# Two-layer LoRA kernel: adapter-A gather and high/low split per batch group, with the start-up loads and engine order rearranged

A Trainium2 kernel in raw Bass, reviewed for correctness before it was run.

## The reference

~~~python
import numpy as np
import jax
import jax.numpy as jnp
def _softmax(x, axis=-1):
    return jax.nn.softmax(x, axis=axis)
def _gelu(x):
    return jax.nn.gelu(x, approximate=True)
def _silu(x):
    return jax.nn.silu(x)
def _sigmoid(x):
    return jax.nn.sigmoid(x)
def _layernorm(x, axis=-1, eps=1e-05):
    m = jnp.mean(x, axis=axis, keepdims=True)
    v = jnp.var(x, axis=axis, keepdims=True)
    return (x - m) / jnp.sqrt(v + eps)
def _scatter_add(tgt, idx, src, axis=0):
    return tgt.at[idx].add(src)
def _segment_sum(src, seg, n):
    return jax.ops.segment_sum(src, seg, n)
kernel_name = 'mk_cond_resid_d2_seqx_r8_bca9c8'
def setup_inputs(seed: int=0):
    np.random.seed(seed)
    _w = jnp.asarray
    def _rec_inputs():
        import jax
        import jax.numpy as jnp
        _rk = jax.random.key(seed)
        x = -0.000125 + 0.9999 * jax.random.normal(jax.random.fold_in(_rk, 1), (64, 32, 512), jnp.float32)
        _lenS = 32 - jax.random.randint(jax.random.fold_in(_rk, 7), (64,), 0, max(1, 32 // 4) + 1, jnp.int32)
        _lenS2 = 32 - jax.random.randint(jax.random.fold_in(_rk, 8), (64,), 0, max(1, 32 // 4) + 1, jnp.int32)
        itok_B_6_15 = jax.random.randint(jax.random.fold_in(_rk, 11), (64,), 6, 16, jnp.int32)
        itok_B_0_23 = jax.random.randint(jax.random.fold_in(_rk, 12), (64,), 0, 24, jnp.int32)
        return (x, itok_B_6_15, itok_B_0_23)
    x, itok_B_6_15, itok_B_0_23 = _rec_inputs()
    def _L0_cond_setup():
        import jax, jax.numpy as jnp
        import numpy as np
        B, S, D_IN, D_OUT = (4, 256, 512, 512)
        RANK, MAX_LORAS = (16, 32)
        key = jax.random.key(seed)
        ks = jax.random.split(key, 6)
        x = jax.random.normal(ks[0], (B, S, D_IN), dtype=jnp.float32)
        adapter_ids = jax.random.randint(ks[1], (B,), 0, MAX_LORAS)
        base_weight = jax.random.normal(ks[2], (D_OUT, D_IN), dtype=jnp.float32) * D_IN ** (-0.5)
        base_bias = jax.random.normal(ks[3], (D_OUT,), dtype=jnp.float32) * 0.01
        lora_A_w = jax.random.normal(ks[4], (MAX_LORAS, RANK, D_IN), dtype=jnp.float32) * D_IN ** (-0.5)
        lora_B_w = jax.random.normal(ks[5], (MAX_LORAS, D_OUT, RANK), dtype=jnp.float32) * RANK ** (-0.5)
        return {'x': x, 'adapter_ids': adapter_ids, 'base_weight': base_weight, 'base_bias': base_bias, 'lora_A_w': lora_A_w, 'lora_B_w': lora_B_w}
    _L0_cond_all = _L0_cond_setup()
    _L0_cond_in = {k: v for k, v in _L0_cond_all.items() if k in ('base_weight', 'base_bias', 'lora_A_w', 'lora_B_w')}
    del _L0_cond_all
    def _L1_cond_setup():
        import jax, jax.numpy as jnp
        import numpy as np
        R = 16
        ALPHA = 32
        SCALING = ALPHA / R
        SLOTS = 32
        IN_F = 512
        OUT_F = 512
        B, T = (8, 128)
        key = jax.random.key(seed)
        k1, k2, k3, k4, k5, k6 = jax.random.split(key, 6)
        x = jax.random.normal(k1, (B, T, IN_F), dtype=jnp.float32)
        adapter_mapping = jax.random.randint(k2, (B,), 0, SLOTS, dtype=jnp.int32)
        W = jax.random.normal(k3, (OUT_F, IN_F), dtype=jnp.float32) * 0.02
        b = jax.random.normal(k4, (OUT_F,), dtype=jnp.float32) * 0.02
        lora_As = jax.random.normal(k5, (SLOTS, IN_F, R), dtype=jnp.float32) * 0.02
        lora_Bs = jax.random.normal(k6, (SLOTS, R, OUT_F), dtype=jnp.float32) * 0.02
        return {'x': x, 'adapter_mapping': adapter_mapping, 'W': W, 'b': b, 'lora_As': lora_As, 'lora_Bs': lora_Bs}
    _L1_cond_all = _L1_cond_setup()
    _L1_cond_in = {k: v for k, v in _L1_cond_all.items() if k in ('W', 'b', 'lora_As', 'lora_Bs')}
    del _L1_cond_all
    return {'x': x, 'itok_B_6_15': itok_B_6_15, 'itok_B_0_23': itok_B_0_23, 'L0_cond_base_weight': _L0_cond_in['base_weight'], 'L0_cond_base_bias': _L0_cond_in['base_bias'], 'L0_cond_lora_A_w': _L0_cond_in['lora_A_w'], 'L0_cond_lora_B_w': _L0_cond_in['lora_B_w'], 'L1_cond_W': _L1_cond_in['W'], 'L1_cond_b': _L1_cond_in['b'], 'L1_cond_lora_As': _L1_cond_in['lora_As'], 'L1_cond_lora_Bs': _L1_cond_in['lora_Bs']}
def reference(x, itok_B_6_15, itok_B_0_23, L0_cond_base_weight, L0_cond_base_bias, L0_cond_lora_A_w, L0_cond_lora_B_w, L1_cond_W, L1_cond_b, L1_cond_lora_As, L1_cond_lora_Bs):
    import jax
    import jax.numpy as jnp
    def _L0_cond_ref(x, adapter_ids, base_weight, base_bias, lora_A_w, lora_B_w):
        import jax, jax.numpy as jnp
        import numpy as np
        B, S, D_IN, D_OUT = (4, 256, 512, 512)
        RANK, MAX_LORAS = (16, 32)
        result = jnp.einsum('bsd,od->bso', x, base_weight) + base_bias
        A = lora_A_w[adapter_ids]
        Bw = lora_B_w[adapter_ids]
        h = jnp.einsum('bsd,brd->bsr', x, A)
        lora_out = jnp.einsum('bsr,bor->bso', h, Bw)
        result = result + lora_out
        return result.astype(x.dtype)
    def _L1_cond_ref(x, adapter_mapping, W, b, lora_As, lora_Bs):
        import jax, jax.numpy as jnp
        import numpy as np
        R = 16
        ALPHA = 32
        SCALING = ALPHA / R
        SLOTS = 32
        IN_F = 512
        OUT_F = 512
        B, T = (8, 128)
        base_out = jnp.einsum('bti,oi->bto', x, W) + b
        A = lora_As[adapter_mapping]
        Bm = lora_Bs[adapter_mapping]
        lora_h = jnp.einsum('bti,bir->btr', x, A)
        lora_out = jnp.einsum('btr,bro->bto', lora_h, Bm)
        return base_out + lora_out * SCALING
    x = x + _L0_cond_ref(x, itok_B_6_15, L0_cond_base_weight, L0_cond_base_bias, L0_cond_lora_A_w, L0_cond_lora_B_w)
    x = x + _L1_cond_ref(x, itok_B_0_23, L1_cond_W, L1_cond_b, L1_cond_lora_As, L1_cond_lora_Bs)
    return x
_drawn_inputs = setup_inputs
def setup_inputs(seed=0):
    import zlib
    import numpy as np
    out = dict(_drawn_inputs(seed))
    spreads = {}
    factors = {'L0_cond_base_bias': 8.0, 'L1_cond_b': 6.394}
    for name, (base, spread) in spreads.items():
        noise = np.random.default_rng([zlib.crc32(name.encode()), seed]).standard_normal(out[name].shape)
        drawn = base * np.exp(spread * noise) if base else spread * noise
        out[name] = jnp.asarray(drawn.astype(out[name].dtype))
    for name, factor in factors.items():
        out[name] = (out[name] * factor).astype(out[name].dtype)
    return out
~~~

## The kernel before

This version passed the check below.

~~~python
from contextlib import ExitStack
import concourse.bass as bass
from concourse import mybir
F32 = mybir.dt.float32
F32R = mybir.dt.float32r
I32 = mybir.dt.int32
U32 = mybir.dt.uint32
ALU = mybir.AluOpType
P = 128
BATCHES, SEQ, FEATURES = 64, 32, 512
ADAPTERS, RANK = 32, 16
TOKENS = BATCHES * SEQ
SLICES = FEATURES // P
CHUNK = 512
CHUNKS = TOKENS // CHUNK
GROUP_BATCHES = P // RANK
GROUP = GROUP_BATCHES * SEQ
GROUPS = CHUNK // GROUP
CHUNK_BATCHES = CHUNK // SEQ
QUADS = 2
QUAD_BATCHES = GROUP_BATCHES // QUADS
QUAD_ROWS = QUAD_BATCHES * RANK
QUAD = QUAD_BATCHES * SEQ
CHUNK_QUADS = GROUPS * QUADS
LAYERS = 2
LORA_SCALE = (1.0, 2.0)
SP_SLICES, POOL_SLICES = (0, 1), (2, 3)
LORA_LAG = 2
H_STEPS = 4
DMA = 16
HI, LO = 0, 1
PASSES = ((HI, HI), (HI, LO), (LO, HI))
def lora_layers_kernel(nc, xT, ids, ids_by_row, w, bias, lora_a, lora_b, outT):
    with ExitStack() as ctx:
        def sb(name, shape, dt=F32):
            return ctx.enter_context(nc.sbuf_tensor(name, shape, dt))
        def psum(name, shape):
            return ctx.enter_context(nc.psum_tensor(name, shape, F32))
        def sem(name):
            return ctx.enter_context(nc.semaphore(name))
        def pair(make, name, *args):
            return [make(f"{name}{n}", *args) for n in range(2)]
        def parts(name, shape):
            return [[sb(f"{name}{n}_{part}", shape, F32R) for part in ("hi", "lo")] for n in range(2)]
        x = sb("x_all", [P, SLICES, TOKENS])
        x_parts = pair(sb, "x_parts", [P, 2, SLICES, CHUNK], F32R)
        w_raw = pair(sb, "w_raw", [P, SLICES, FEATURES])
        w_parts = parts("w", [P, SLICES, SLICES, P])
        bias_sb = sb("bias_sb", [P, LAYERS * SLICES])
        a_raw = pair(sb, "a_raw", [P, CHUNK_BATCHES, SLICES, RANK])
        a_parts = pair(sb, "a_parts", [P, SLICES, CHUNK_QUADS, 2, QUAD_ROWS], F32R)
        b_raw = pair(sb, "b_raw", [P, CHUNKS * GROUPS, FEATURES])
        b_parts = parts("b", [P, GROUPS, FEATURES])
        h_other = sb("h_other", [P, GROUPS, 2, QUAD])
        h_both = sb("h_both", [P, GROUPS, 2, QUAD])
        h_sum = sb("h_sum", [P, GROUPS, QUAD])
        h_masked = sb("h_masked", [P, GROUPS, QUAD])
        h_parts = [sb(f"h_{part}", [P, GROUPS, GROUP], F32R) for part in ("hi", "lo")]
        own_in_group = sb("own_in_group", [P, GROUP_BATCHES, SEQ])
        own_batch = sb("own_batch", [P, QUAD_BATCHES, SEQ])
        ids_sb = sb("ids_sb", [1, LAYERS * BATCHES], I32)
        ids_row_sb = sb("ids_row_sb", [P, LAYERS * CHUNKS * GROUPS], I32)
        partition = sb("partition", [P, 1], I32)
        rank_row = sb("rank_row", [P, 1], I32)
        rank_row_f = sb("rank_row_f", [P, 1])
        b_index = sb("b_index", [P, LAYERS * CHUNKS * GROUPS], U32)
        out_bank = [psum(f"out_bank{m}", [P, CHUNK]) for m in range(SLICES)]
        h_bank = [psum(f"h_bank{g}", [P, QUADS, 2, QUAD]) for g in range(GROUPS)]
        ids_landed = sem("ids_landed")
        ids_row_landed = sem("ids_row_landed")
        bias_landed = sem("bias_landed")
        w0_landed = [sem(f"w0_landed{k}") for k in range(SLICES)]
        w1_landed = sem("w1_landed")
        x0_landed = [sem(f"x0_landed{k}") for k in range(SLICES)]
        x1_landed = sem("x_chunk1_landed")
        x_rest_landed = sem("x_rest_landed")
        a_landed = pair(sem, "a_landed")
        b_landed = [sem(f"b_landed_phase{q}") for q in range(3)]
        b_rest_landed = sem("b_rest_landed")
        stored = sem("stored")
        index_steps = sem("index_steps")
        mask_steps = sem("mask_steps")
        w_hi = pair(sem, "w_hi")
        w_lo = pair(sem, "w_lo")
        x_hi = pair(sem, "x_hi")
        x_lo = pair(sem, "x_lo")
        a_hi = pair(sem, "a_hi")
        a_lo = pair(sem, "a_lo")
        b_hi = pair(sem, "b_hi")
        b_lo = pair(sem, "b_lo")
        h_moved = sem("h_moved")
        h_steps = sem("h_steps")
        h_hi = sem("h_hi")
        h_lo = sem("h_lo")
        h_zero = sem("h_zero")
        bank_evicted = sem("bank_evicted")
        h_ready = sem("h_ready")
        bank_ready = sem("bank_ready")
        xT_v = xT.rearrange("(p k) t -> p k t", k=SLICES)
        outT_v = outT.rearrange("(p k) t -> p k t", k=SLICES)
        w_v = [v.rearrange("(p k) m q -> p k (m q)", k=SLICES) for v in w]
        def chunk_of(c):
            return bass.ds(c * CHUNK, CHUNK)
        def f32(ap):
            return ap.bitcast(F32)
        def a_part(s, part):
            return a_parts[s][:, :, :, part, :]
        def a_quads(s):
            return a_raw[s][:].rearrange("p b k r -> p k b r")
        def quad_rows(u):
            return slice(u * QUAD_ROWS, (u + 1) * QUAD_ROWS)
        block = ctx.enter_context(nc.Block())
        @block.sync
        def _(sp):
            for k in SP_SLICES:
                sp.dma_start(w_raw[0][:, k, :], w_v[0][:, k, :]).then_inc(w0_landed[k], DMA)
                sp.dma_start(x[:, k, 0:CHUNK], xT_v[:, k, 0:CHUNK]).then_inc(x0_landed[k], DMA)
                if k == 0:
                    sp.dma_start(ids_sb[:], ids).then_inc(ids_landed, DMA)
            sp.wait_ge(ids_landed, DMA)
            id_regs = [sp.alloc_register(f"adapter_id{b}") for b in range(CHUNK_BATCHES)]
            def gather_a(s, n, c):
                sp.load(id_regs, ids_sb[0:1, bass.ds(n * BATCHES + c * CHUNK_BATCHES, CHUNK_BATCHES)])
                for b in range(CHUNK_BATCHES):
                    adapter = sp.snap(id_regs[b], min_val=0, max_val=ADAPTERS - 1)
                    sp.dma_start(a_raw[s][:, b, :, :].rearrange("p k r -> p (k r)"),
                                 lora_a[n][bass.ds(adapter, 1)].rearrange("a p e -> (a p) e")
                                 ).then_inc(a_landed[s], DMA)
            gather_a(0, 0, 0)
            gather_a(1, 0, 1)
            with sp.Fori(0, CHUNKS - 2) as j:
                sp.wait_ge(a_lo[0], j + 1)
                gather_a(0, 1, j)
                sp.wait_ge(a_lo[1], j + 1)
                gather_a(1, 0, j + 2)
            sp.wait_ge(a_lo[0], CHUNKS - 1)
            gather_a(0, 1, CHUNKS - 2)
            sp.wait_ge(a_lo[1], CHUNKS - 1)
            gather_a(1, 1, CHUNKS - 1)
        @block.gpsimd
        def _(pool):
            pool.iota(partition[:], pattern=[[0, 1]], base=0, channel_multiplier=1).then_inc(index_steps, 1)
            pool.dma_start(ids_row_sb[:], ids_by_row).then_inc(ids_row_landed, DMA)
            pool.memset(own_in_group[:], 1.0).then_inc(mask_steps, 1)
            for k in POOL_SLICES:
                pool.dma_start(w_raw[0][:, k, :], w_v[0][:, k, :]).then_inc(w0_landed[k], DMA)
                pool.dma_start(x[:, k, 0:CHUNK], xT_v[:, k, 0:CHUNK]).then_inc(x0_landed[k], DMA)
            pool.wait_ge(index_steps, 4)
            def gather_b(n, g, landed):
                col = n * CHUNKS * GROUPS + g
                pool.indirect_dma_start(
                    out=b_raw[n][:, g, :], out_offset=None, in_=lora_b[n],
                    in_offset=bass.IndirectOffsetOnAxis(ap=b_index[:, col:col + 1], axis=0),
                ).then_inc(landed, DMA)
            def load_chunk(c, landed):
                pool.dma_start(x[:, :, c * CHUNK:(c + 1) * CHUNK],
                               xT_v[:, :, c * CHUNK:(c + 1) * CHUNK]).then_inc(landed, DMA)
            for g in range(GROUPS):
                gather_b(0, g, b_landed[0])
            pool.wait_ge(mask_steps, 1)
            pool.affine_select(out=own_in_group[:], in_=own_in_group[:], compare_op=ALU.is_ge, fill=0.0,
                               base=0, pattern=[[-RANK, GROUP_BATCHES], [0, SEQ]],
                               channel_multiplier=1).then_inc(mask_steps, 1)
            pool.wait_ge(mask_steps, 2)
            pool.affine_select(out=own_in_group[:], in_=own_in_group[:], compare_op=ALU.is_ge, fill=0.0,
                               base=RANK - 1, pattern=[[RANK, GROUP_BATCHES], [0, SEQ]],
                               channel_multiplier=-1).then_inc(mask_steps, 1)
            pool.dma_start(bias_sb[:], bias).then_inc(bias_landed, DMA)
            pool.wait_ge(x0_landed[SLICES - 1], DMA)
            load_chunk(1, x1_landed)
            for g in range(GROUPS, 2 * GROUPS):
                gather_b(0, g, b_landed[1])
            pool.wait_ge(a_landed[0], DMA * CHUNK_BATCHES)
            pool.dma_start(w_raw[1][:], w_v[1]).then_inc(w1_landed, DMA)
            for g in range(GROUPS):
                gather_b(1, g, b_landed[2])
            def b_low(s, n, c, phases_of_set):
                pool.wait_ge(b_hi[s], phases_of_set + 1)
                pool.tensor_tensor(b_parts[s][LO][:], b_raw[n][:, bass.ds(c * GROUPS, GROUPS), :],
                                   f32(b_parts[s][HI][:]), ALU.subtract).then_inc(b_lo[s], 1)
            def low_parts(s, n, c, phases_of_set):
                pool.wait_ge(a_hi[s], phases_of_set + 1)
                pool.tensor_tensor(a_part(s, LO), a_quads(s), f32(a_part(s, HI)), ALU.subtract
                                   ).then_inc(a_lo[s], 1)
                b_low(s, n, c, phases_of_set)
            b_low(1, 0, 1, 0)
            for c in range(2, CHUNKS):
                load_chunk(c, x_rest_landed)
                for g in range(c * GROUPS, (c + 1) * GROUPS):
                    gather_b(0, g, b_rest_landed)
            for g in range(GROUPS, CHUNKS * GROUPS):
                gather_b(1, g, b_rest_landed)
            with pool.Fori(0, CHUNKS - 2) as j:
                low_parts(0, 1, j, j + 1)
                low_parts(1, 0, j + 2, j + 1)
            low_parts(0, 1, CHUNKS - 2, CHUNKS - 1)
            low_parts(1, 1, CHUNKS - 1, CHUNKS - 1)
        @block.scalar
        def _(act):
            act.wait_ge(index_steps, 2)
            nc.scalar.copy(rank_row_f[:], rank_row[:]).then_inc(index_steps, 1)
            def x_high(s, c, k):
                nc.scalar.copy(x_parts[s][:, HI, k, :], x[:, k, chunk_of(c)]).then_inc(x_hi[s], 1)
            def a_high(s):
                nc.scalar.copy(a_part(s, HI), a_quads(s)).then_inc(a_hi[s], 1)
            def b_high(s, n, c):
                nc.scalar.copy(b_parts[s][HI][:], b_raw[n][:, bass.ds(c * GROUPS, GROUPS), :]
                               ).then_inc(b_hi[s], 1)
            def h_move(q):
                for g in range(GROUPS):
                    act.wait_ge(h_ready, GROUPS * q + g + 1)
                    for u in range(QUADS):
                        nc.scalar.copy(h_other[quad_rows(u), g, :, :],
                                       h_bank[g][quad_rows(1 - u), u, :, :]).then_inc(h_moved, 1)
            def h_high(q):
                for g in range(GROUPS):
                    act.wait_ge(h_steps, H_STEPS * (GROUPS * q + g + 1))
                    for u in range(QUADS):
                        nc.scalar.copy(h_parts[HI][quad_rows(u), g, u * QUAD:(u + 1) * QUAD],
                                       h_masked[quad_rows(u), g, :]).then_inc(h_hi, 1)
            def phase(s, n, c, q, phases_of_set):
                act.wait_ge(bank_ready, SLICES * (q - 1))
                for k in range(SLICES):
                    x_high(s, c, k)
                h_move(q - 1)
                act.wait_ge(a_landed[s], DMA * CHUNK_BATCHES * (phases_of_set + 1))
                a_high(s)
                b_high(s, n, c)
                h_high(q - 1)
            def store(c, q):
                for m in range(SLICES):
                    act.wait_ge(bank_evicted, SLICES * q + m + 1)
                    act.dma_start(outT_v[:, m, chunk_of(c)], x[:, m, chunk_of(c)]).then_inc(stored, DMA)
            for k in range(SLICES):
                act.wait_ge(x0_landed[k], DMA)
                x_high(0, 0, k)
            act.wait_ge(b_landed[0], DMA * GROUPS)
            b_high(0, 0, 0)
            act.wait_ge(a_landed[0], DMA * CHUNK_BATCHES)
            a_high(0)
            act.wait_ge(x1_landed, DMA)
            for k in range(SLICES):
                x_high(1, 1, k)
            h_move(0)
            h_high(0)
            act.wait_ge(b_landed[1], DMA * GROUPS)
            b_high(1, 0, 1)
            act.wait_ge(a_landed[1], DMA * CHUNK_BATCHES)
            a_high(1)
            act.wait_ge(w1_landed, DMA)
            for k in range(SLICES):
                nc.scalar.copy(w_parts[1][HI][:, k, :, :], w_raw[1][:, k, :]).then_inc(w_hi[1], 1)
            act.wait_ge(b_landed[2], DMA * GROUPS)
            def phase_l1(j):
                act.wait_ge(bank_evicted, SLICES * (2 * j + 1))
                phase(0, 1, j, 2 * j + 2, j + 1)
            phase_l1(0)
            act.wait_ge(x_rest_landed, DMA * (CHUNKS - 2))
            act.wait_ge(b_rest_landed, DMA * GROUPS * (LAYERS * CHUNKS - 3))
            with act.Fori(0, CHUNKS - 2) as j:
                phase(1, 0, j + 2, 2 * j + 3, j + 1)
                store(j, 2 * j + 2)
                phase_l1(j + 1)
            act.wait_ge(bank_evicted, SLICES * (2 * CHUNKS - 2))
            phase(1, 1, CHUNKS - 1, 2 * CHUNKS - 1, CHUNKS - 1)
            store(CHUNKS - 2, 2 * CHUNKS - 2)
            h_move(2 * CHUNKS - 1)
            h_high(2 * CHUNKS - 1)
            store(CHUNKS - 1, 2 * CHUNKS - 1)
            act.wait_ge(stored, DMA * SLICES * CHUNKS)
        @block.vector
        def _(dve):
            for part in (HI, LO):
                dve.memset(f32(h_parts[part][:]), 0.0).then_inc(h_zero, 1)
            dve.wait_ge(index_steps, 1)
            dve.tensor_scalar(rank_row[:], partition[:], RANK - 1, None, ALU.bitwise_and
                              ).then_inc(index_steps, 1)
            dve.wait_ge(index_steps, 3)
            dve.wait_ge(ids_row_landed, DMA)
            dve.tensor_scalar(b_index[:], ids_row_sb[:], float(RANK), rank_row_f[:, 0:1], ALU.mult, ALU.add
                              ).then_inc(index_steps, 1)
            def w_low(n, k):
                dve.wait_ge(w_hi[n], k + 1)
                dve.tensor_tensor(w_parts[n][LO][:, k, :, :].rearrange("p m q -> p (m q)"),
                                  w_raw[n][:, k, :],
                                  f32(w_parts[n][HI][:, k, :, :]).rearrange("p m q -> p (m q)"),
                                  ALU.subtract).then_inc(w_lo[n], 1)
            def x_low(s, c, phases_of_set):
                for k in range(SLICES):
                    dve.wait_ge(x_hi[s], SLICES * phases_of_set + k + 1)
                    dve.tensor_tensor(x_parts[s][:, LO, k, :], x[:, k, chunk_of(c)],
                                      f32(x_parts[s][:, HI, k, :]), ALU.subtract).then_inc(x_lo[s], 1)
            def mask_and_low(n, q):
                for g in range(GROUPS):
                    before = H_STEPS * (GROUPS * q + g)
                    dve.wait_ge(h_moved, QUADS * (GROUPS * q + g + 1))
                    for u in range(QUADS):
                        dve.tensor_tensor(h_both[quad_rows(u), g, :, :], h_bank[g][quad_rows(u), u, :, :],
                                          h_other[quad_rows(u), g, :, :], ALU.add).then_inc(h_steps, 1)
                    dve.wait_ge(h_steps, before + 2)
                    dve.tensor_tensor(h_sum[:, g, :], h_both[:, g, HI, :], h_both[:, g, LO, :], ALU.add
                                      ).then_inc(h_steps, 1)
                    dve.wait_ge(h_steps, before + 3)
                    dve.scalar_tensor_tensor(
                        out=h_masked[:, g, :], in0=h_sum[:, g, :], scalar=LORA_SCALE[n],
                        in1=own_batch[:].rearrange("p b s -> p (b s)"), op0=ALU.mult, op1=ALU.mult,
                    ).then_inc(h_steps, 1)
                for g in range(GROUPS):
                    for u in range(QUADS):
                        dve.wait_ge(h_hi, QUADS * (GROUPS * q + g) + u + 1)
                        block_of = (quad_rows(u), g, slice(u * QUAD, (u + 1) * QUAD))
                        dve.tensor_tensor(h_parts[LO][block_of], h_masked[quad_rows(u), g, :],
                                          f32(h_parts[HI][block_of]), ALU.subtract).then_inc(h_lo, 1)
            def evict(n, c, q):
                for m in range(SLICES):
                    dve.wait_ge(bank_ready, SLICES * q + m + 1)
                    col = n * SLICES + m
                    dve.scalar_tensor_tensor(
                        out=x[:, m, chunk_of(c)], in0=out_bank[m][:], scalar=bias_sb[:, col:col + 1],
                        in1=x[:, m, chunk_of(c)], op0=ALU.add, op1=ALU.add).then_inc(bank_evicted, 1)
            for k in range(SLICES):
                dve.wait_ge(w0_landed[k], DMA)
                dve.tensor_copy(w_parts[0][HI][:, k, :, :].rearrange("p m q -> p (m q)"), w_raw[0][:, k, :]
                                ).then_inc(w_hi[0], 1)
                w_low(0, k)
                dve.wait_ge(x_hi[0], k + 1)
                dve.tensor_tensor(x_parts[0][:, LO, k, :], x[:, k, 0:CHUNK],
                                  f32(x_parts[0][:, HI, k, :]), ALU.subtract).then_inc(x_lo[0], 1)
            dve.wait_ge(b_hi[0], 1)
            dve.tensor_tensor(b_parts[0][LO][:], b_raw[0][:, 0:GROUPS, :], f32(b_parts[0][HI][:]),
                              ALU.subtract).then_inc(b_lo[0], 1)
            dve.wait_ge(a_hi[0], 1)
            dve.tensor_tensor(a_part(0, LO), a_quads(0), f32(a_part(0, HI)), ALU.subtract
                              ).then_inc(a_lo[0], 1)
            dve.wait_ge(mask_steps, 3)
            dve.tensor_tensor(own_batch[:], own_in_group[:, 0:QUAD_BATCHES, :],
                              own_in_group[:, QUAD_BATCHES:, :], ALU.add).then_inc(mask_steps, 1)
            dve.wait_ge(mask_steps, 4)
            dve.wait_ge(bias_landed, DMA)
            x_low(1, 1, 0)
            mask_and_low(0, 0)
            dve.wait_ge(a_hi[1], 1)
            dve.tensor_tensor(a_part(1, LO), a_quads(1), f32(a_part(1, HI)), ALU.subtract
                              ).then_inc(a_lo[1], 1)
            evict(0, 0, 0)
            for k in range(SLICES):
                w_low(1, k)
            x_low(0, 0, 1)
            mask_and_low(0, 1)
            evict(0, 1, 1)
            with dve.Fori(0, CHUNKS - 2) as j:
                x_low(1, j + 2, j + 1)
                mask_and_low(1, 2 * j + 2)
                evict(1, j, 2 * j + 2)
                x_low(0, j + 1, j + 2)
                mask_and_low(0, 2 * j + 3)
                evict(0, j + 2, 2 * j + 3)
            x_low(1, CHUNKS - 1, CHUNKS - 1)
            mask_and_low(1, 2 * CHUNKS - 2)
            evict(1, CHUNKS - 2, 2 * CHUNKS - 2)
            mask_and_low(1, 2 * CHUNKS - 1)
            evict(1, CHUNKS - 1, 2 * CHUNKS - 1)
        @block.tensor
        def _(pe):
            def base(s, n, m, k, part_of_w, part_of_x, first):
                return nc.tensor.matmul(out_bank[m][:], w_parts[n][part_of_w][:, k, m, :],
                                        x_parts[s][:, part_of_x, k, :], start=first, stop=False)
            def lora_down(s, g):
                for u in range(QUADS):
                    quad = g * QUADS + u
                    for k in range(SLICES):
                        last = nc.tensor.matmul(
                            h_bank[g][:, u, :, :], a_parts[s][:, k, quad, :, :].rearrange("p a c -> p (a c)"),
                            x_parts[s][:, :, k, quad * QUAD:(quad + 1) * QUAD],
                            start=(k == 0), stop=(k == SLICES - 1))
                last.then_inc(h_ready, 1)
            def lora_up(s, m, g):
                for i, (part_of_b, part_of_h) in enumerate(PASSES):
                    last = nc.tensor.matmul(
                        out_bank[m][:, g * GROUP:(g + 1) * GROUP],
                        b_parts[s][part_of_b][:, g, m * P:(m + 1) * P], h_parts[part_of_h][:, g, :],
                        start=False, stop=(g == GROUPS - 1 and i == len(PASSES) - 1))
                return last
            def finish_bank(s, m):
                for g in range(GROUPS):
                    last = lora_up(s, m, g)
                last.then_inc(bank_ready, 1)
            def phase(s, n, q, phases_of_set):
                pe.wait_ge(x_lo[s], SLICES * (phases_of_set + 1))
                for m in range(SLICES):
                    pe.wait_ge(bank_evicted, SLICES * (q - 1) + m + 1)
                    for k in range(SLICES):
                        for i, (part_of_w, part_of_x) in enumerate(PASSES):
                            base(s, n, m, k, part_of_w, part_of_x, k == 0 and i == 0)
                    if m == 0:
                        pe.wait_ge(a_lo[s], phases_of_set + 1)
                        pe.wait_ge(h_steps, H_STEPS * GROUPS * q)
                        for g in range(GROUPS):
                            lora_down(s, g)
                    if m == LORA_LAG:
                        pe.wait_ge(b_lo[s], phases_of_set + 1)
                        pe.wait_ge(h_lo, QUADS * GROUPS * (q + 1))
                        for done in range(m):
                            finish_bank(s, done)
                    if m >= LORA_LAG:
                        finish_bank(s, m)
            for k in range(SLICES):
                pe.wait_ge(w_hi[0], k + 1)
                pe.wait_ge(x_hi[0], k + 1)
                for m in range(SLICES):
                    base(0, 0, m, k, HI, HI, k == 0)
                if k == SLICES - 1:
                    break
                pe.wait_ge(w_lo[0], k + 1)
                for m in range(SLICES):
                    base(0, 0, m, k, LO, HI, False)
                pe.wait_ge(x_lo[0], k + 1)
                for m in range(SLICES):
                    base(0, 0, m, k, HI, LO, False)
            pe.wait_ge(x_lo[0], SLICES)
            pe.wait_ge(a_lo[0], 1)
            for g in range(GROUPS):
                lora_down(0, g)
            pe.wait_ge(w_lo[0], SLICES)
            for part_of_w, part_of_x in PASSES[1:]:
                for m in range(SLICES):
                    base(0, 0, m, SLICES - 1, part_of_w, part_of_x, False)
            pe.wait_ge(b_lo[0], 1)
            for g in range(GROUPS):
                pe.wait_ge(h_lo, QUADS * (g + 1))
                for m in range(SLICES):
                    last = lora_up(0, m, g)
                    if g == GROUPS - 1:
                        last.then_inc(bank_ready, 1)
            with pe.Fori(0, CHUNKS - 1) as j:
                phase(1, 0, 2 * j + 1, j)
                pe.wait_ge(w_lo[1], SLICES)
                phase(0, 1, 2 * j + 2, j + 1)
            phase(1, 1, 2 * CHUNKS - 1, CHUNKS - 1)
def kernel(x, itok_B_6_15, itok_B_0_23, L0_cond_base_weight, L0_cond_base_bias, L0_cond_lora_A_w,
           L0_cond_lora_B_w, L1_cond_W, L1_cond_b, L1_cond_lora_As, L1_cond_lora_Bs):
    import numpy as np
    import concourse.bacc as bacc
    from concourse.bass_utils import run_bass_kernel_spmd
    def arr(a):
        return np.ascontiguousarray(np.asarray(a))
    def feature_slices(a):
        a = np.asarray(a)
        return arr(a.reshape(a.shape[:-1] + (P, SLICES)).swapaxes(-1, -2))
    ids = np.stack([np.asarray(itok_B_6_15), np.asarray(itok_B_0_23)])
    by_row = np.repeat(ids.reshape(LAYERS, CHUNKS * GROUPS, GROUP_BATCHES).transpose(2, 0, 1), RANK, axis=0)
    ins = {
        "in_xT": arr(np.asarray(x).reshape(TOKENS, FEATURES).T),
        "in_ids": arr(ids.reshape(1, LAYERS * BATCHES)),
        "in_ids_by_row": arr(by_row.reshape(P, LAYERS * CHUNKS * GROUPS)),
        "in_w0": feature_slices(np.asarray(L0_cond_base_weight).T),
        "in_w1": feature_slices(np.asarray(L1_cond_W).T),
        "in_bias": arr(np.concatenate([np.asarray(L0_cond_base_bias).reshape(P, SLICES),
                                       np.asarray(L1_cond_b).reshape(P, SLICES)], axis=1)),
        "in_a0": arr(np.asarray(L0_cond_lora_A_w).transpose(0, 2, 1)).reshape(ADAPTERS, P, SLICES * RANK),
        "in_a1": arr(L1_cond_lora_As).reshape(ADAPTERS, P, SLICES * RANK),
        "in_b0": feature_slices(np.asarray(L0_cond_lora_B_w).transpose(0, 2, 1)).reshape(
            ADAPTERS * RANK, FEATURES),
        "in_b1": feature_slices(L1_cond_lora_Bs).reshape(ADAPTERS * RANK, FEATURES),
    }
    nc = bacc.Bacc("TRN2", target_bir_lowering=False, num_devices=1)
    t = {name: nc.dram_tensor(name, a.shape, mybir.dt.from_np(a.dtype), kind="ExternalInput").ap()
         for name, a in ins.items()}
    out = nc.dram_tensor("out_yT", (FEATURES, TOKENS), F32, kind="ExternalOutput").ap()
    lora_layers_kernel(nc, t["in_xT"], t["in_ids"], t["in_ids_by_row"], (t["in_w0"], t["in_w1"]),
                       t["in_bias"], (t["in_a0"], t["in_a1"]), (t["in_b0"], t["in_b1"]), out)
    r = run_bass_kernel_spmd(nc, [ins], core_ids=[0])
    return arr(r.results[0]["out_yT"].T).reshape(BATCHES, SEQ, FEATURES)
~~~

## The change

The change shortens the start of the pipeline. The adapter-A matrices of a chunk are now split into high and low parts one group of eight batches at a time, so the down-projection of group 0 can start while group 1 is still arriving; the first gather of each buffer set gets its own semaphore per group. The loads of x chunks 1 and 2 are issued earlier, and the scalar and vector queues are reordered so that each step sits near the time its data lands. The arithmetic is unchanged.

~~~diff
--- before.py
+++ after.py
@@ -73,8 +73,9 @@
         w1_landed = sem("w1_landed")
         x0_landed = [sem(f"x0_landed{k}") for k in range(SLICES)]
         x1_landed = sem("x_chunk1_landed")
         x_rest_landed = sem("x_rest_landed")
+        a_first_landed = [[sem(f"a_landed_phase{q}_group{g}") for g in range(GROUPS)] for q in range(2)]
         a_landed = pair(sem, "a_landed")
         b_landed = [sem(f"b_landed_phase{q}") for q in range(3)]
         b_rest_landed = sem("b_rest_landed")
         stored = sem("stored")
@@ -102,12 +103,12 @@
         def chunk_of(c):
             return bass.ds(c * CHUNK, CHUNK)
         def f32(ap):
             return ap.bitcast(F32)
-        def a_part(s, part):
-            return a_parts[s][:, :, :, part, :]
-        def a_quads(s):
-            return a_raw[s][:].rearrange("p b k r -> p k b r")
+        def a_part(s, part, g):
+            return a_parts[s][:, :, g * QUADS:(g + 1) * QUADS, part, :]
+        def a_whole(s, g):
+            return a_raw[s][:, g * GROUP_BATCHES:(g + 1) * GROUP_BATCHES].rearrange("p b k r -> p k b r")
         def quad_rows(u):
             return slice(u * QUAD_ROWS, (u + 1) * QUAD_ROWS)
         block = ctx.enter_context(nc.Block())
         @block.sync
@@ -118,35 +119,34 @@
                 if k == 0:
                     sp.dma_start(ids_sb[:], ids).then_inc(ids_landed, DMA)
             sp.wait_ge(ids_landed, DMA)
             id_regs = [sp.alloc_register(f"adapter_id{b}") for b in range(CHUNK_BATCHES)]
-            def gather_a(s, n, c):
+            def gather_a(s, n, c, landed):
                 sp.load(id_regs, ids_sb[0:1, bass.ds(n * BATCHES + c * CHUNK_BATCHES, CHUNK_BATCHES)])
                 for b in range(CHUNK_BATCHES):
                     adapter = sp.snap(id_regs[b], min_val=0, max_val=ADAPTERS - 1)
                     sp.dma_start(a_raw[s][:, b, :, :].rearrange("p k r -> p (k r)"),
                                  lora_a[n][bass.ds(adapter, 1)].rearrange("a p e -> (a p) e")
-                                 ).then_inc(a_landed[s], DMA)
-            gather_a(0, 0, 0)
-            gather_a(1, 0, 1)
+                                 ).then_inc(landed[b // GROUP_BATCHES], DMA)
+            gather_a(0, 0, 0, a_first_landed[0])
+            gather_a(1, 0, 1, a_first_landed[1])
             with sp.Fori(0, CHUNKS - 2) as j:
-                sp.wait_ge(a_lo[0], j + 1)
-                gather_a(0, 1, j)
-                sp.wait_ge(a_lo[1], j + 1)
-                gather_a(1, 0, j + 2)
-            sp.wait_ge(a_lo[0], CHUNKS - 1)
-            gather_a(0, 1, CHUNKS - 2)
-            sp.wait_ge(a_lo[1], CHUNKS - 1)
-            gather_a(1, 1, CHUNKS - 1)
+                sp.wait_ge(a_lo[0], GROUPS * (j + 1))
+                gather_a(0, 1, j, [a_landed[0]] * GROUPS)
+                sp.wait_ge(a_lo[1], GROUPS * (j + 1))
+                gather_a(1, 0, j + 2, [a_landed[1]] * GROUPS)
+            sp.wait_ge(a_lo[0], GROUPS * (CHUNKS - 1))
+            gather_a(0, 1, CHUNKS - 2, [a_landed[0]] * GROUPS)
+            sp.wait_ge(a_lo[1], GROUPS * (CHUNKS - 1))
+            gather_a(1, 1, CHUNKS - 1, [a_landed[1]] * GROUPS)
         @block.gpsimd
         def _(pool):
             pool.iota(partition[:], pattern=[[0, 1]], base=0, channel_multiplier=1).then_inc(index_steps, 1)
             pool.dma_start(ids_row_sb[:], ids_by_row).then_inc(ids_row_landed, DMA)
             pool.memset(own_in_group[:], 1.0).then_inc(mask_steps, 1)
             for k in POOL_SLICES:
                 pool.dma_start(w_raw[0][:, k, :], w_v[0][:, k, :]).then_inc(w0_landed[k], DMA)
                 pool.dma_start(x[:, k, 0:CHUNK], xT_v[:, k, 0:CHUNK]).then_inc(x0_landed[k], DMA)
-            pool.wait_ge(index_steps, 4)
             def gather_b(n, g, landed):
                 col = n * CHUNKS * GROUPS + g
                 pool.indirect_dma_start(
                     out=b_raw[n][:, g, :], out_offset=None, in_=lora_b[n],
@@ -154,8 +154,10 @@
                 ).then_inc(landed, DMA)
             def load_chunk(c, landed):
                 pool.dma_start(x[:, :, c * CHUNK:(c + 1) * CHUNK],
                                xT_v[:, :, c * CHUNK:(c + 1) * CHUNK]).then_inc(landed, DMA)
+            load_chunk(1, x1_landed)
+            pool.wait_ge(index_steps, 4)
             for g in range(GROUPS):
                 gather_b(0, g, b_landed[0])
             pool.wait_ge(mask_steps, 1)
             pool.affine_select(out=own_in_group[:], in_=own_in_group[:], compare_op=ALU.is_ge, fill=0.0,
@@ -165,28 +167,30 @@
             pool.affine_select(out=own_in_group[:], in_=own_in_group[:], compare_op=ALU.is_ge, fill=0.0,
                                base=RANK - 1, pattern=[[RANK, GROUP_BATCHES], [0, SEQ]],
                                channel_multiplier=-1).then_inc(mask_steps, 1)
             pool.dma_start(bias_sb[:], bias).then_inc(bias_landed, DMA)
-            pool.wait_ge(x0_landed[SLICES - 1], DMA)
-            load_chunk(1, x1_landed)
             for g in range(GROUPS, 2 * GROUPS):
                 gather_b(0, g, b_landed[1])
-            pool.wait_ge(a_landed[0], DMA * CHUNK_BATCHES)
+            pool.wait_ge(a_first_landed[0][GROUPS - 1], DMA * GROUP_BATCHES)
             pool.dma_start(w_raw[1][:], w_v[1]).then_inc(w1_landed, DMA)
             for g in range(GROUPS):
                 gather_b(1, g, b_landed[2])
+            pool.wait_ge(a_first_landed[1][GROUPS - 1], DMA * GROUP_BATCHES)
+            load_chunk(2, x_rest_landed)
             def b_low(s, n, c, phases_of_set):
                 pool.wait_ge(b_hi[s], phases_of_set + 1)
                 pool.tensor_tensor(b_parts[s][LO][:], b_raw[n][:, bass.ds(c * GROUPS, GROUPS), :],
                                    f32(b_parts[s][HI][:]), ALU.subtract).then_inc(b_lo[s], 1)
             def low_parts(s, n, c, phases_of_set):
-                pool.wait_ge(a_hi[s], phases_of_set + 1)
-                pool.tensor_tensor(a_part(s, LO), a_quads(s), f32(a_part(s, HI)), ALU.subtract
-                                   ).then_inc(a_lo[s], 1)
+                for g in range(GROUPS):
+                    pool.wait_ge(a_hi[s], GROUPS * phases_of_set + g + 1)
+                    pool.tensor_tensor(a_part(s, LO, g), a_whole(s, g), f32(a_part(s, HI, g)), ALU.subtract
+                                       ).then_inc(a_lo[s], 1)
                 b_low(s, n, c, phases_of_set)
             b_low(1, 0, 1, 0)
             for c in range(2, CHUNKS):
-                load_chunk(c, x_rest_landed)
+                if c > 2:
+                    load_chunk(c, x_rest_landed)
                 for g in range(c * GROUPS, (c + 1) * GROUPS):
                     gather_b(0, g, b_rest_landed)
             for g in range(GROUPS, CHUNKS * GROUPS):
                 gather_b(1, g, b_rest_landed)
@@ -200,10 +204,10 @@
             act.wait_ge(index_steps, 2)
             nc.scalar.copy(rank_row_f[:], rank_row[:]).then_inc(index_steps, 1)
             def x_high(s, c, k):
                 nc.scalar.copy(x_parts[s][:, HI, k, :], x[:, k, chunk_of(c)]).then_inc(x_hi[s], 1)
-            def a_high(s):
-                nc.scalar.copy(a_part(s, HI), a_quads(s)).then_inc(a_hi[s], 1)
+            def a_high(s, g):
+                nc.scalar.copy(a_part(s, HI, g), a_whole(s, g)).then_inc(a_hi[s], 1)
             def b_high(s, n, c):
                 nc.scalar.copy(b_parts[s][HI][:], b_raw[n][:, bass.ds(c * GROUPS, GROUPS), :]
                                ).then_inc(b_hi[s], 1)
             def h_move(q):
@@ -222,10 +226,11 @@
                 act.wait_ge(bank_ready, SLICES * (q - 1))
                 for k in range(SLICES):
                     x_high(s, c, k)
                 h_move(q - 1)
-                act.wait_ge(a_landed[s], DMA * CHUNK_BATCHES * (phases_of_set + 1))
-                a_high(s)
+                act.wait_ge(a_landed[s], DMA * CHUNK_BATCHES * phases_of_set)
+                for g in range(GROUPS):
+                    a_high(s, g)
                 b_high(s, n, c)
                 h_high(q - 1)
             def store(c, q):
                 for m in range(SLICES):
@@ -233,21 +238,25 @@
                     act.dma_start(outT_v[:, m, chunk_of(c)], x[:, m, chunk_of(c)]).then_inc(stored, DMA)
             for k in range(SLICES):
                 act.wait_ge(x0_landed[k], DMA)
                 x_high(0, 0, k)
+            act.wait_ge(a_first_landed[0][0], DMA * GROUP_BATCHES)
+            a_high(0, 0)
+            act.wait_ge(x1_landed, DMA)
+            for k in range(SLICES):
+                x_high(1, 1, k)
+            act.wait_ge(a_first_landed[0][1], DMA * GROUP_BATCHES)
+            a_high(0, 1)
             act.wait_ge(b_landed[0], DMA * GROUPS)
             b_high(0, 0, 0)
-            act.wait_ge(a_landed[0], DMA * CHUNK_BATCHES)
-            a_high(0)
-            act.wait_ge(x1_landed, DMA)
-            for k in range(SLICES):
-                x_high(1, 1, k)
             h_move(0)
             h_high(0)
+            act.wait_ge(a_first_landed[1][0], DMA * GROUP_BATCHES)
+            a_high(1, 0)
             act.wait_ge(b_landed[1], DMA * GROUPS)
             b_high(1, 0, 1)
-            act.wait_ge(a_landed[1], DMA * CHUNK_BATCHES)
-            a_high(1)
+            act.wait_ge(a_first_landed[1][1], DMA * GROUP_BATCHES)
+            a_high(1, 1)
             act.wait_ge(w1_landed, DMA)
             for k in range(SLICES):
                 nc.scalar.copy(w_parts[1][HI][:, k, :, :], w_raw[1][:, k, :]).then_inc(w_hi[1], 1)
             act.wait_ge(b_landed[2], DMA * GROUPS)
@@ -325,29 +334,31 @@
                 w_low(0, k)
                 dve.wait_ge(x_hi[0], k + 1)
                 dve.tensor_tensor(x_parts[0][:, LO, k, :], x[:, k, 0:CHUNK],
                                   f32(x_parts[0][:, HI, k, :]), ALU.subtract).then_inc(x_lo[0], 1)
-            dve.wait_ge(b_hi[0], 1)
-            dve.tensor_tensor(b_parts[0][LO][:], b_raw[0][:, 0:GROUPS, :], f32(b_parts[0][HI][:]),
-                              ALU.subtract).then_inc(b_lo[0], 1)
-            dve.wait_ge(a_hi[0], 1)
-            dve.tensor_tensor(a_part(0, LO), a_quads(0), f32(a_part(0, HI)), ALU.subtract
-                              ).then_inc(a_lo[0], 1)
+            def a_low(s, g):
+                dve.wait_ge(a_hi[s], g + 1)
+                dve.tensor_tensor(a_part(s, LO, g), a_whole(s, g), f32(a_part(s, HI, g)), ALU.subtract
+                                  ).then_inc(a_lo[s], 1)
+            a_low(0, 0)
             dve.wait_ge(mask_steps, 3)
             dve.tensor_tensor(own_batch[:], own_in_group[:, 0:QUAD_BATCHES, :],
                               own_in_group[:, QUAD_BATCHES:, :], ALU.add).then_inc(mask_steps, 1)
             dve.wait_ge(mask_steps, 4)
             dve.wait_ge(bias_landed, DMA)
             x_low(1, 1, 0)
+            a_low(0, 1)
+            dve.wait_ge(b_hi[0], 1)
+            dve.tensor_tensor(b_parts[0][LO][:], b_raw[0][:, 0:GROUPS, :], f32(b_parts[0][HI][:]),
+                              ALU.subtract).then_inc(b_lo[0], 1)
             mask_and_low(0, 0)
-            dve.wait_ge(a_hi[1], 1)
-            dve.tensor_tensor(a_part(1, LO), a_quads(1), f32(a_part(1, HI)), ALU.subtract
-                              ).then_inc(a_lo[1], 1)
+            a_low(1, 0)
             evict(0, 0, 0)
-            for k in range(SLICES):
-                w_low(1, k)
+            a_low(1, 1)
             x_low(0, 0, 1)
             mask_and_low(0, 1)
+            for k in range(SLICES):
+                w_low(1, k)
             evict(0, 1, 1)
             with dve.Fori(0, CHUNKS - 2) as j:
                 x_low(1, j + 2, j + 1)
                 mask_and_low(1, 2 * j + 2)
@@ -392,11 +403,11 @@
                     for k in range(SLICES):
                         for i, (part_of_w, part_of_x) in enumerate(PASSES):
                             base(s, n, m, k, part_of_w, part_of_x, k == 0 and i == 0)
                     if m == 0:
-                        pe.wait_ge(a_lo[s], phases_of_set + 1)
                         pe.wait_ge(h_steps, H_STEPS * GROUPS * q)
                         for g in range(GROUPS):
+                            pe.wait_ge(a_lo[s], GROUPS * phases_of_set + g + 1)
                             lora_down(s, g)
                     if m == LORA_LAG:
                         pe.wait_ge(b_lo[s], phases_of_set + 1)
                         pe.wait_ge(h_lo, QUADS * GROUPS * (q + 1))
@@ -417,10 +428,10 @@
                 pe.wait_ge(x_lo[0], k + 1)
                 for m in range(SLICES):
                     base(0, 0, m, k, HI, LO, False)
             pe.wait_ge(x_lo[0], SLICES)
-            pe.wait_ge(a_lo[0], 1)
             for g in range(GROUPS):
+                pe.wait_ge(a_lo[0], g + 1)
                 lora_down(0, g)
             pe.wait_ge(w_lo[0], SLICES)
             for part_of_w, part_of_x in PASSES[1:]:
                 for m in range(SLICES):
~~~

## The check

The check is the build for the chip, then a run in the instruction-level simulator with its race detector on. The run must end, and the outputs must be finite and agree with the reference within bounds. The ways it can end:

A. it passes
B. a data race: two accesses to the same memory (SBUF, PSUM or DRAM) that nothing orders, a PSUM bank conflict among them
C. a semaphore race: a wait that different increments can meet, or an increment or clear that is not ordered with a wait and can change what the wait sees
D. deadlock or hang: instructions wait on each other for ever, whether the build finds the cycle, the simulator stops, or the run times out
E. NaN or inf turns up in an output or on the way
F. wrong values: finite, but they differ from the reference by more than the check allows
G. a read of memory that was never written or still holds another tile's data, or an access out of bounds
H. the build refuses the kernel: no space, an operand or instruction that the hardware rules do not allow, or a check of the builder such as low-precision accumulation
I. the chip stops the program with an error

## The review, before the run

**Counts on the adapter-A semaphores (highest risk).** Here `GROUPS`=2, `GROUP_BATCHES`=8 and `CHUNK_BATCHES`=16.
- `a_first_landed[q][g]`: `landed[b // GROUP_BATCHES]` puts 8 DMAs of 16 on each semaphore. Every wait asks for 128, the full total, so a partial count from DMAs in flight cannot pass.
- `a_landed[s]` no longer counts the first gather. Three gathers of 256 follow per set. `DMA * CHUNK_BATCHES * phases_of_set` asks for 256, 512 and 768 at `phases_of_set` 1, 2 and 3, on both sets.
- `a_hi[s]` and `a_lo[s]` gain 2 per phase. PE and Pool wait for `GROUPS * phases_of_set + g + 1`, which is 1,2 / 3,4 / 5,6 / 7,8 on PE and 3 to 8 on Pool. SP waits for 2, 4 and 6.
- `a_lo` passes from DVE to Pool after the first phase. Pool's first increment follows `a_hi` 3, then `a_landed` 256, then SP's wait for `a_lo` 2. The two producers are ordered.

**Reuse of `a_raw` and `a_parts`.**
- SP overwrites `a_raw[s]` only after both groups' subtractions. Each of those waited for ScalarE's copy, which waited for that group's landing.
- `a_high` overwrites `a_parts[s]` after `act.wait_ge(bank_ready, SLICES * (q - 1))`, so PE has finished phase q-2, the last user of the set.
- Pool's LO write follows that through `a_hi`.

**Concurrent halves.** This place deserves the least trust. ScalarE now writes `a_part(s, HI, 1)` while DVE or Pool writes `a_part(s, LO, 0)` and PE reads quads 0 and 1.
- The sets are quads {0,1} and {2,3} of each slice, so no byte is shared. Only the bounding ranges interleave.
- The old version already left `load_chunk(1)` unordered with reads of x chunk 0 in the same interleaved way, and it passed.

**Deadlock, engine by engine.**
- ScalarE reaches `h_move(0)` after both `a_high(0, g)`. DVE runs `a_low(0, 0)`, the mask, `x_low(1, 1, 0)`, `a_low(0, 1)`, the low part of B, then `mask_and_low(0, 0)`. ScalarE has issued each input by then.
- `a_low(1, 0)` needs `a_high(1, 0)`, which follows `h_high(0)`. That needs only the first half of `mask_and_low(0, 0)`.
- `a_low(1, 1)` after `evict(0, 0, 0)` needs `b_landed[1]` and SP's unconditional second gather. PE phase 1 needs it only at its second `lora_down`.
- `w_low(1, k)` now follows `mask_and_low(0, 1)`. `w_hi[1]` is produced before `phase_l1(0)`, and PE wants `w_lo[1]` only before phase 2.
- Pool's new waits on `a_first_landed` depend on SP alone.

**Early x loads.** Chunks 1 and 2 go to bytes nobody has touched, so dropping the `x0_landed` wait loses only throttling. `x_rest_landed` still receives 2×16 and is waited at 32. `if c > 2` prevents a second load of chunk 2.

**DVE reordering.**
- `x_low(0, 0, 1)` reads evicted x through `bank_evicted` 4, then ScalarE, then `x_hi[0]`.
- `x_parts[0]` LO is free because `evict(0, 0, 0)` waited for `bank_ready` 4.
- `bias_landed` and `mask_steps` are still waited before use.

**PSUM.** `h_bank[0]` and `h_bank[1]` are separate full banks, so ScalarE reading one while PE fills the other does not meet the bank collision that the Trainium skill's "PSUM — Partial Sum Buffer" describes. `h_steps` still guards reuse, before the group loop.

**Shapes and build.**
- `a_part` is [128,4,2,64] and `a_whole` is [128,4,8,16], both 512 elements per partition in the same (k, batch, rank) order. The old pair differed in the same way.
- The output can no longer fold its slice and quad dimensions, leaving three free dimensions. The old input already needed three.
- Indexing `a_raw` with two of four indices is ordinary slicing.
- Four more semaphores remain below the 256 on the core, of which some are reserved.

**Numerics.** The splits, products and accumulation order within each bank are the same.

Chances: A 90%, B 3%, C 2%, D 2%, E 0.5%, F 0.5%, G 0.5%, H 1%, I 0.5%.

Forecast: A

## The result

The version passed the check.

## Why

The result shows that the build, the run with the race detector and the comparison all succeeded. The reasons below come from the code. No run with a line left out is shown, so each slip named here is "not run".

**Adapter-A landing counts.** `landed[b // GROUP_BATCHES]` sends 8 DMAs of 16 to each first-phase semaphore, and each wait asks for `DMA * GROUP_BATCHES`, or 128. That is the full total, so no partial completion can meet it. After that, `a_landed[s]` receives three gathers of 256, and ScalarE's `DMA * CHUNK_BATCHES * phases_of_set` asks for 256, 512 and 768.

Slip (not run): keep the old `(phases_of_set + 1)`. ScalarE in `phase_l1(0)` would then wait for 512. SP would have issued the first 256 and would stand, one trip later, at `sp.wait_ge(a_lo[0], GROUPS * (j + 1))`, asking for 4. Pool adds 3 and 4 only after `a_hi[0]` 3 and 4, which ScalarE issues after its wait. That is a cycle.

**Reuse of `a_raw`.** SP waits for `a_lo` 2, 4 and 6. Each value means that both groups have been subtracted, and every subtraction follows ScalarE's copy of the same group through `a_hi`.

Slip (not run): leave SP at `j + 1`. On the first trip, one finished group would release the gather while batches 8 to 15 could still be in use, which is a race.

**Reuse of `a_parts`.** ScalarE's `act.wait_ge(bank_ready, SLICES * (q - 1))` means PE has finished phase q-2, the last user of the set. The low part follows through `a_hi`. PE asks for `GROUPS * phases_of_set + g + 1` before each `lora_down`.

Slip (not run): keep `phases_of_set + 1` on PE. At `phases_of_set` 1 the wait for 2 is already met by the first phase, so PE would not wait for the new low part.

**Two groups in flight.** While one group is written, the other may be read. `g * QUADS:(g + 1) * QUADS` gives quads {0,1} and {2,3}, so no element is shared although the address ranges interleave. The detector accepted this.

**Early x loads.** Chunks 1 and 2 go to columns that nothing reads before `x1_landed` or `x_rest_landed`. The latter still totals 32, because `if c > 2` stops a second load of chunk 2.

Slip (not run): without that test the total is 48. The wait for 32 could then be met by the two chunk-2 loads.

**Order of the queues.** DVE's `w_low(1, k)` now follows `mask_and_low(0, 1)`. It still precedes `evict(0, 1, 1)`, and PE first waits for `w_lo[1]` before phase 2. The inputs of `mask_and_low(0, 1)` come from PE's phase 1 and ScalarE's `phase_l1(0)`. Neither needs `w_lo[1]`.

**Not settled.** No timing is shown, so whether the start became shorter is open. The size of the numerical margin is not shown either.

## On a chip

Whether the rearranged loads and the per-group split save time on a chip, and whether the float32r products there agree with the simulator's, is open; nothing shown settles either. The full-count waits on the landing semaphores should carry over, since the Trainium skill's "DMA: Bandwidth & Descriptors" says that only the full increment means the data has landed.

## The review in hindsight

The forecast was right. What decided it was counting every adapter-A semaphore on all its producers and consumers: 128 on each first-phase semaphore, then 256, 512 and 768 on `a_landed`, and two steps per phase on `a_hi` and `a_lo`, with SP at 2, 4 and 6. The change altered both the unit and the origin of these counts, so a single stale wait would have shown up there.

The interleaved halves of `a_parts` were named as the least trusted place. They were closed by working out the quads and by pointing to the already passing version, where `load_chunk(1)` wrote between columns that other engines read.

One argument was thinner than it could be. The deadlock section covers `w_low(1, k)` by saying where `w_hi[1]` is produced and when PE wants `w_lo[1]`. It does not trace that `mask_and_low(0, 1)`, now in front of it, depends on `h_high(1)`, on `a_landed[0]` at 256 and so on SP seeing `a_lo[0]` at 2. That chain holds, because both `a_low(0, g)` calls come earlier on DVE.

## What to carry to other kernels

When one step is split into several, list every wait and increment on its semaphores and recompute each for every loop trip, on the engines whose code moved little as well. When the first use of a buffer gets its own semaphore, the steady-state count starts one use lower, so check its base as well as its step. Where several DMAs share a semaphore, wait for the full total of what has been issued and check that no later DMA on it can be issued before that wait is met, because the Trainium skill's "DMA: Bandwidth & Descriptors" says that intermediate values do not tell which bytes have landed.
